# A change to a kernel

A Trainium2 kernel in raw Bass. Each change is traced through the code before it is run; then its result is given, and at the end why.

## The inputs

The reference program's inputs, by name, type and shape:

~~~text
x: float32 [1250, 512]
src: int32 [21250]
dst: int32 [21250]
L0_gnn_eps: float32 []
L0_gnn_W1: float32 [512, 1024]
L0_gnn_b1: float32 [1024]
L0_gnn_g1: float32 [1024]
L0_gnn_be1: float32 [1024]
L0_gnn_W2: float32 [1024, 512]
L0_gnn_b2: float32 [512]
L0_gnn_g2: float32 [512]
L0_gnn_be2: float32 [512]
L1_gnn_W1: float32 [512, 256]
L1_gnn_b1: float32 [256]
L1_gnn_W2: float32 [256, 512]
L1_gnn_b2: float32 [512]
~~~

## The kernel

This version passes the check below. Parts that the changes do not touch are left out, as marked.

~~~python
from contextlib import ExitStack
import concourse.bass as bass
from concourse import mybir
from concourse.alu_op_type import AluOpType as ALU
F32 = mybir.dt.float32
F32R = mybir.dt.float32r
BF16 = mybir.dt.bfloat16
I32 = mybir.dt.int32
ACT = mybir.ActivationFunctionType
AX_X = mybir.AxisListType.X
P = 128
EPS = 1e-5
BANK = 512
def cdiv(a, b):
    return -(-a // b)
def gnn_kernel(nc, x, src, dst, eps, w1, b1, g1, be1, w2, b2, g2, be2, lw1, lb1, lw2, lb2, out, a_spill):
    N, D = x.shape
    (E,) = src.shape
    H = w1.shape[1]
    L = lw1.shape[1]
    NT = cdiv(N, P)
    rows = [min(P, N - P * k) for k in range(NT)]
    DT, HT, LT = D // P, H // P, L // P
    WIN = 10
    NW = N // WIN
    RUN = 2 * P
    WG = 5
    NG = NW // WG
    KEYS = NT * WIN
    GCOLS = WG * KEYS
    ER = NW
    EC = E // ER
    assert N % WIN == 0 and NW % WG == 0 and E % ER == 0 and GCOLS <= BANK and NW <= P
    CH = [(0, 250), (250, 750), (750, 1250)]
    CHG = [5, 15, 25]
    assert CH[-1][1] == N and all(g * WG * WIN == c[1] for g, c in zip(CHG, CH))
    last_order = [1, 2, 0]
    BT = HT + DT
    BIG = 4096.0
    ctx = ExitStack()
    with ctx:
        def sem(name):
            return ctx.enter_context(nc.semaphore(name))
        base = cdiv(nc.sbuf_base, 64) * 64
        KB = 1024
# ... lines 46 to 48 left out
        R_W = R_W1S + DT * H * 4
        assert R_W >= R_H0 + 2 * DT * N * 4
        R_HOT = R_W + 32 * KB
        R_MISC = R_HOT + 2 * cdiv(N * 4, 64) * 64
        cursor = [R_MISC]
        def at(name, shape, dt, offset):
            return nc.alloc_sbuf_tensor_at(name, shape, dt, offset=offset)
        def misc(name, shape, dt):
            n = 4 if dt != BF16 else 2
            for s in shape[1:]:
                n *= s
            o = cursor[0]
            cursor[0] += cdiv(n, 32) * 32
            return at(name, shape, dt, o)
        xs = at("xs", [P, NT, D], F32, R_X)
        w1s = at("w1s", [P, DT, H], F32, R_W1S)
# ... lines 65 to 67 left out
        AT = at("AT", [P, NT, N], F32R, R_AT)
        h0h = [at(f"h0h{c}", [P, DT, c1 - c0], F32R, R_H0 + 2 * DT * c0 * 4) for c, (c0, c1) in enumerate(CH)]
        h0l = [at(f"h0l{c}", [P, DT, c1 - c0], F32R, R_H0 + DT * (c0 + c1) * 4) for c, (c0, c1) in enumerate(CH)]
        wh = at("wh", [P, HT, DT * P], F32R, R_W)
# ... lines 72 to 84 left out
        A = [at("A0", [P, 8, N], F32R, R_X2), at("A1", [P, NT - 8, N], F32R, R_AT)]
# ... lines 86 to 89 left out
        nodes = at("nodes", [P, N], F32, R_H0)
# ... lines 91 to 93 left out
        gen_0 = at("gen_0", [P, BANK], BF16, R_H0 + 10 * KB)
        TMP = [R_W]
        def tmp(name, shape, dt):
            o = TMP[0]
            TMP[0] += cdiv(shape[1] * 4, 32) * 32
            return at(name, shape, dt, o)
        dst_i = tmp("dst_i", [P, EC], I32)
        src_i = tmp("src_i", [P, EC], I32)
        dst_f = tmp("dst_f", [P, EC + 1], F32)
# ... lines 103 to 105 left out
        after = tmp("after", [P, NW], F32)
        below = tmp("below", [P, NW], F32)
        edge_row = tmp("edge_row", [P, NW], F32)
        less = tmp("less", [P, EC], F32)
        lo_n = tmp("lo_n", [P, 3], F32)
# ... lines 111 to 122 left out
        n_out = tmp("n_out", [P, 1], F32)
        par_r = tmp("par_r", [P, P], F32)
        ident = misc("ident", [P, P], F32)
# ... lines 126 to 128 left out
        win_col = misc("win_col", [P, 1], F32)
        ones = misc("ones", [P, 1], F32)
        one_r = misc("one_r", [1, P], F32R)
        flag = misc("flag", [1, 1], I32)
        eps_in = misc("eps_in", [P, 1], F32)
        eps1 = misc("eps1", [P, 1], F32)
        diag = misc("diag", [P, P], F32)
        epsc = misc("epsc", [P, 1], F32)
        par = misc("par", [P, 3 * BT], F32)
# ... lines 138 to 160 left out
        ps = ctx.enter_context(nc.psum_tensor("ps", [P, 8, BANK], F32))
        dst_in, prev_in, src_in, eps_in_s, par_in, lb1_in, b2_in = (
            sem(n) for n in ("dst_in", "prev_in", "src_in", "eps_in_s", "par_in", "lb1_in", "b2_in"))
        x_in, x_in2, w1_in, w2_in, lw_in, x_again = (sem(n) for n in ("x_in", "x_in2", "w1_in", "w2_in", "lw_in", "x_again"))
        stored = sem("stored")
        spilled = [sem(f"spilled{i}") for i in range(len(stage))]
        A_in = [sem(f"A_in{i}") for i in range(cdiv(NT, 2))]
        prev_set, const, ident_set = sem("prev_set"), sem("const"), sem("ident_set")
        dve = sem("dve")
        pool = sem("pool")
        rowsel, rowed, start_set, run_d_in, run_s_in = (
            sem(n) for n in ("rowsel", "rowed", "start_set", "run_d_in", "run_s_in"))
        keys_set, keys_T, counted, flag_set, par_T, par_set, diag_set = (
            sem(n) for n in ("keys_set", "keys_T", "counted", "flag_set", "par_T", "par_set", "diag_set"))
        xh_set, xl_set, w1h_set, w1l_set = (sem(n) for n in ("xh_set", "xl_set", "w1h_set", "w1l_set"))
        hot, built, AT_set = sem("hot"), sem("built"), sem("AT_set")
        gen_hot, gen_used, gen_sum, gen_copied = (
            sem(n) for n in ("gen_hot", "gen_used", "gen_sum", "gen_copied"))
        h0_sum, h0h_set, h0l_set = sem("h0_sum"), sem("h0h_set"), sem("h0l_set")
# ... lines 180 to 190 left out
        y_sum, ln2_mean, ln2_var, ln2_std, ln2_aff, out_even, out_odd = (
            sem(n) for n in ("y_sum", "ln2_mean", "ln2_var", "ln2_std", "ln2_aff", "out_even", "out_odd"))
        full = P * (N // P)
        def zbank(t, n):
            return 2 + 3 * (t % 2) + n
        def a1(part, kt):
            return part[kt // (HT // 2)][:, kt % (HT // 2), :]
        def a_rows(k):
            return A[0][:, k, :] if k < 8 else A[1][:, k - 8, :]
        AQ = cdiv(N, BANK)
        NJ = NT * AQ
        JT = 6
        assert NJ % JT == 0 and NJ // JT <= HT // 2 + 1 and NJ % len(stage) == 0
        VB = cdiv(LT * N, BANK)
# ... lines 205 to 215 left out
        def v_needed(k):
            return 1 + max(v_order.index(f // BANK) for m in range(LT)
                           for f in (m * N + P * k, m * N + P * k + rows[k] - 1))
        def part_cols(j):
            q = j % AQ
            return q * BANK, min(N, (q + 1) * BANK)
        def part_out(j):
            c0, c1 = part_cols(j)
            r = rows[j // AQ]
            return stage[j % len(stage)][0:r, 0:c1 - c0], ps[0:r, j % 2, 0:c1 - c0]
        NI = len(CH) * DT
# ... lines 227 to 237 left out
        def _(sp):
            sp.dma_start(dst_i[0:ER, :], dst.rearrange("(p f) -> p f", p=ER)).then_inc(dst_in, 16)
            sp.wait_ge(prev_set, 1)
            with nc.allow_non_contiguous_dma("one column of the edge rows"):
                sp.dma_start(prev_i[1:ER, :], dst.rearrange("(p f) -> p f", p=ER)[0:ER - 1, EC - 1:EC]
                             ).then_inc(prev_in, 16)
            sp.dma_start(src_i[0:ER, :], src.rearrange("(p f) -> p f", p=ER)).then_inc(src_in, 16)
            sp.dma_start(lb1r[:, :], lb1.rearrange("(o d) -> o d", o=1)).then_inc(lb1_in, 16)
            sp.wait_ge(run_d_in, 16)
            half = NT // 2
            sp.dma_start(xs[:, 0:half, :], x[0:half * P, :].rearrange("(t p) d -> p t d", p=P)).then_inc(x_in, 16)
            sp.dma_start(xs[:, half:NT - 1, :], x[half * P:full, :].rearrange("(t p) d -> p t d", p=P)
                         ).then_inc(x_in2, 16)
            sp.dma_start(xs[0:rows[-1], NT - 1, :], x[full:N, :]).then_inc(x_in2, 16)
            sp.dma_start(w1s[:, :, :], w1.rearrange("(k p) n -> p k n", p=P)).then_inc(w1_in, 16)
            sp.dma_start(b2_all[:, :], lb2.rearrange("(o d) -> o d", o=1).broadcast_to([P, D])).then_inc(b2_in, 16)
            sp.wait_ge(h0_sum, NI)
            sp.dma_start(w2s[:, :, :], w2.rearrange("(k p) n -> p k n", p=P)).then_inc(w2_in, 16)
            for j in range(NJ):
                sp.wait_ge((A_act, A_dve)[j % 2], j // 2 + 1)
                kd = j // AQ
                c0, c1 = part_cols(j)
                sp.dma_start(a_spill[P * kd:P * kd + rows[kd], c0:c1], part_out(j)[0]
                             ).then_inc(spilled[j % len(stage)], 16)
            sp.wait_ge(z_sum, HT)
            sp.dma_start(lws[:, :, :], lw1.rearrange("(k p) n -> p k n", p=P)).then_inc(lw_in, 16)
            sp.dma_start(lw2s[:, :, :], lw2.rearrange("(k p) n -> p k n", p=P)).then_inc(lw_in, 16)
            for i in range(len(stage)):
                sp.wait_ge(spilled[i], 16 * (NJ // len(stage)))
            sp.wait_ge(w2h_set, HT)
            sp.wait_ge(w2l_set, HT)
            sp.dma_start(xs[:, 0:NT - 1, :], x[0:full, :].rearrange("(t p) d -> p t d", p=P)).then_inc(x_again, 16)
            sp.dma_start(xs[0:rows[-1], NT - 1, :], x[full:N, :]).then_inc(x_again, 16)
            sp.wait_ge(a1_first_used, 1)
            for i, k in enumerate(range(0, NT, 2)):
                if k == 8:
                    sp.wait_ge(z_part, len(CH))
                if rows[k + 1] == P:
                    sp.dma_start(A[0][:, k:k + 2, :].bitcast(F32), a_spill[P * k:P * k + 2 * P, :].rearrange(
                        "(t p) n -> p t n", p=P)).then_inc(A_in[i], 16)
                else:
                    sp.dma_start(a_rows(k).bitcast(F32), a_spill[P * k:P * k + P, :]).then_inc(A_in[i], 16)
                    sp.dma_start(a_rows(k + 1)[0:rows[k + 1], :].bitcast(F32), a_spill[P * k + P:N, :]).then_inc(A_in[i], 16)
            for k in range(NT):
                sp.wait_ge((out_even, out_odd)[k % 2], k // 2 + 1)
                sp.dma_start(out[P * k:P * k + rows[k], :], xs[0:rows[k], k, :]).then_inc(stored, 16)
            sp.wait_ge(stored, 16 * NT)
            sp.wait_ge(src_in, 16)
        @block.gpsimd
        def _(pl):
            n = [0]
            def link(ins):
                n[0] += 1
                ins.then_inc(pool, 1)
                pl.wait_ge(pool, n[0])
            nc.gpsimd.memset(prev_i[:, :], -1).then_inc(prev_set, 1)
            nc.gpsimd.iota(win_row[:, :], pattern=[[WIN, NW]], base=0, channel_multiplier=0,
                           allow_small_or_imprecise_dtypes=True).then_inc(const, 1)
            nc.gpsimd.iota(win_col[:, :], pattern=[[0, 1]], base=0, channel_multiplier=WIN,
                           allow_small_or_imprecise_dtypes=True).then_inc(const, 1)
            nc.gpsimd.memset(dst_f[:, EC:EC + 1], float(EC)).then_inc(const, 1)
            nc.gpsimd.memset(ones[:, :], 1.0).then_inc(const, 1)
            nc.gpsimd.iota(iota2[:, :, :], pattern=[[1, P], [0, 2]], base=0, channel_multiplier=0,
                           allow_small_or_imprecise_dtypes=True).then_inc(const, 1)
            link(nc.gpsimd.memset(ident[:, :], 0.0))
            nc.gpsimd.affine_select(out=ident[:, :], in_=ident[:, :], compare_op=ALU.not_equal, fill=1.0,
                                    base=0, pattern=[[-1, P]], channel_multiplier=1).then_inc(ident_set, 1)
            nc.gpsimd.memset(epsc[:, :], EPS).then_inc(const, 1)
            nc.gpsimd.memset(one_r[:, :].bitcast(F32), 1.0).then_inc(const, 1)
            pl.wait_ge(start_set, 1)
            nc.gpsimd.indirect_dma_start(run_d[0:NW, :], None, dst.rearrange("(e o) -> e o", o=1),
                                         bass.IndirectOffsetOnAxis(ap=start_i[0:NW, :], axis=0)).then_inc(run_d_in, 16)
            nc.gpsimd.indirect_dma_start(run_s[0:NW, :], None, src.rearrange("(e o) -> e o", o=1),
                                         bass.IndirectOffsetOnAxis(ap=start_i[0:NW, :], axis=0)).then_inc(run_s_in, 16)
            nc.gpsimd.iota(nodes[:, :], pattern=[[1, N]], base=0, channel_multiplier=0,
                           allow_small_or_imprecise_dtypes=True).then_inc(const, 1)
            nc.gpsimd.memset(gen_0[:, :], 0.0).then_inc(const, 1)
            for k in range(NT):
                pl.wait_ge(xh_set, k + 1)
                nc.gpsimd.tensor_tensor(xl[0:rows[k], k, :], xs[0:rows[k], k, :],
                                        xh[0:rows[k], k, :].bitcast(F32), ALU.subtract).then_inc(xl_set, 1)
            pl.wait_ge(w1h_set, 1)
            for d in range(DT):
                nc.gpsimd.tensor_tensor(wl[:, :, d * P:d * P + P], w1s[:, d, :].rearrange("p (m c) -> p m c", c=P),
                                        wh[:, :, d * P:d * P + P].bitcast(F32), ALU.subtract).then_inc(w1l_set, 1)
            pl.wait_ge(h0_sum, NI)
            for k in range(NT):
                own = AT[0:rows[k], k, P * k:P * k + rows[k]]
                nc.gpsimd.tensor_tensor(own, own.bitcast(F32), ident[0:rows[k], 0:rows[k]], ALU.add
                                        ).then_inc(loops_set, 1)
            for t in range(HT):
                pl.wait_ge(w2h_set, t + 1)
                nc.gpsimd.tensor_tensor(wl[:, t, :], w2s[:, t, :], wh[:, t, :].bitcast(F32),
                                        ALU.subtract).then_inc(w2l_set, 1)
                if t < HT - 1:
                    pl.wait_ge(a1h_set, t + 1)
                    nc.gpsimd.tensor_tensor(a1(a1l, t), a32[t % 2][:, :], a1(a1h, t).bitcast(F32),
                                            ALU.subtract).then_inc(a1l_set, 1)
            pl.wait_ge(lwh_set, 3)
            nc.gpsimd.tensor_tensor(lw1l[:, :, :], lws[:, :, :], lw1h[:, :, :].bitcast(F32),
                                    ALU.subtract).then_inc(lwl_set, 1)
# ... lines 339 to 342 left out
            def u_low(k):
                pl.wait_ge(uh_set, k + 1)
                nc.gpsimd.tensor_tensor(ul[0:rows[k], k, :], u32[0:rows[k], k % 2, :],
                                        uh[0:rows[k], k, :].bitcast(F32), ALU.subtract).then_inc(ul_set, 1)
            for k in range(NT):
                u_low(k)
            for k in range(0, NT, 2):
                pl.wait_ge(ln2_aff, k + 1)
                r = rows[k]
                nc.gpsimd.tensor_scalar(xs[0:r, k, :], xs[0:r, k, :], ln_r[0:r, k, 0:1], ln_r[0:r, k, 1:2],
                                        ALU.mult, ALU.add).then_inc(out_even, 1)
        @block.scalar
        def _(act):
            for r, (v, t) in enumerate(((b1, HT), (g1, HT), (be1, HT), (b2, DT), (g2, DT), (be2, DT))):
                r0 = r * HT if r < 3 else 3 * HT + (r - 3) * DT
                act.dma_start(par_r[r0:r0 + t, :], v.rearrange("(t p) -> t p", p=P)).then_inc(par_in, 16)
            act.dma_start(eps_in[:, :], eps.rearrange("(o d) -> o d", o=1).broadcast_to([P, 1])).then_inc(eps_in_s, 16)
            for k in range(NT):
                if k == 0:
                    act.wait_ge(x_in, 16)
                if k == NT // 2:
                    act.wait_ge(x_in2, 32)
                nc.scalar.activation(xh[0:rows[k], k, :], xs[0:rows[k], k, :], ACT.Copy).then_inc(xh_set, 1)
            def group_out(g):
                act.wait_ge(built, g + 1)
                nc.scalar.activation(
                    AT[:, :, g * WG * WIN:(g + 1) * WG * WIN].rearrange("p k (w d) -> p k w d", w=WG),
                    ps[:, g % 2, 0:GCOLS].rearrange("p (w k d) -> p k w d", w=WG, k=NT), ACT.Copy
                ).then_inc(AT_set, 1)
            def h0_high(i):
                c, d = divmod(i, DT)
                c0, c1 = CH[c]
                act.wait_ge(h0_sum, i + 1)
                if i == NI - DT:
                    act.wait_ge(w1l_set, DT)
                nc.scalar.activation(h0h[c][:, d, :], ps[:, 2 + i % 6, 0:c1 - c0], ACT.Copy).then_inc(h0h_set, 1)
            act.wait_ge(flag_set, 1)
            bad = act.value_load(flag[0:1, 0:1], min_val=0, max_val=1)
            with act.If(bad == 0):
                for g in range(NG):
                    group_out(g)
                    if g == 8:
                        act.wait_ge(w1_in, 16)
                        nc.scalar.activation(wh[:, :, :].rearrange("p m (k c) -> p k m c", c=P),
                                             w1s[:, :, :].rearrange("p k (m c) -> p k m c", c=P),
                                             ACT.Copy).then_inc(w1h_set, 1)
                    for i in items_after[g]:
                        h0_high(i)
            with act.Else():
                act.wait_ge(AT_set, NG)
                act.wait_ge(w1_in, 16)
                nc.scalar.activation(wh[:, :, :].rearrange("p m (k c) -> p k m c", c=P),
                                     w1s[:, :, :].rearrange("p k (m c) -> p k m c", c=P),
                                     ACT.Copy).then_inc(w1h_set, 1)
                for i in range(NI - DT):
                    h0_high(i)
            for i in range(NI - DT, NI):
# ... lines 400 to 416 left out
            def w2_high(t):
                act.wait_ge(z_sum, t + 1)
                if t == 0:
                    act.wait_ge(w2_in, 16)
                nc.scalar.activation(wh[:, t, :], w2s[:, t, :], ACT.Copy).then_inc(w2h_set, 1)
            def A_out(j):
                act.wait_ge(A_T, j + 1)
                if j >= len(stage):
                    act.wait_ge(spilled[j % len(stage)], 16 * (j // len(stage)))
                o, i = part_out(j)
                nc.scalar.activation(o, i, ACT.Copy).then_inc(A_act, 1)
# ... lines 428 to 455 left out
            def ln_root(k):
                act.wait_ge(ln_var, k + 1)
                r = rows[k]
                nc.scalar.activation(ln_std[0:r, k:k + 1], ln_mv[0:r, k, 1:2], ACT.Sqrt,
                                     bias=epsc[0:r, :]).then_inc(ln_std_s, 1)
            def ln_apply(k):
                act.wait_ge(ln_aff, k + 1)
                r = rows[k]
                nc.scalar.activation(xs[0:r, k, :], xs[0:r, k, :], ACT.Identity, bias=ln_r[0:r, k, 1:2],
                                     scale=ln_r[0:r, k, 0:1]).then_inc(x1_set, 1)
            def xt_high(k):
                r = rows[k]
                act.wait_ge(x1_T, k + 1)
                if k == 0:
                    act.wait_ge(lwl_set, 3)
                if k >= 2:
                    act.wait_ge(u_sum, k - 1)
                nc.scalar.activation(xth[:, k % 2, :].rearrange("p (d c) -> p d c", c=P)[:, :, 0:r],
                                     ps[:, 1, :].rearrange("p (d c) -> p d c", c=P)[:, :, 0:r],
                                     ACT.Copy).then_inc(xth_set, 1)
            def u_relu(k):
                r = rows[k]
                act.wait_ge(u_sum, k + 1)
                if k >= 2:
                    act.wait_ge(ul_set, k - 1)
                nc.scalar.activation(u32[0:r, k % 2, :], ps[0:r, 2, 0:L], ACT.Relu).then_inc(u32_set, 1)
                act.wait_ge(u32_set, k + 1)
                nc.scalar.activation(uh[0:r, k, :], u32[0:r, k % 2, :], ACT.Copy).then_inc(uh_set, 1)
# ... lines 484 to 498 left out
            def ln2_root(k):
                act.wait_ge(ln2_mean, k + 1)
                if k == 0:
                    act.wait_ge(ul_set, NT)
                    act.wait_ge(u_sum, NT)
                r = rows[k]
                nc.scalar.activation(sq[k % 2][0:r, :], xs[0:r, k, :], ACT.Square, bias=ln_m[0:r, k, 1:2],
                                     accum_out=ln_q[0:r, k:k + 1]).then_inc(ln2_var, 1)
                act.wait_ge(ln2_var, k + 1)
                nc.scalar.activation(ln_std[0:r, k:k + 1], ln_q[0:r, k:k + 1], ACT.Sqrt,
                                     bias=epsc[0:r, :], scale=1.0 / D).then_inc(ln2_std, 1)
            def ln2_apply(k):
                act.wait_ge(ln2_aff, k + 1)
                r = rows[k]
                nc.scalar.activation(xs[0:r, k, :], xs[0:r, k, :], ACT.Identity, bias=ln_r[0:r, k, 1:2],
                                     scale=ln_r[0:r, k, 0:1]).then_inc(out_odd, 1)
# ... lines 515 to 520 left out
        def _(v):
            n = [0]
            def link(ins):
                n[0] += 1
                ins.then_inc(dve, 1)
                v.wait_ge(dve, n[0])
            v.wait_ge(dst_in, 16)
            v.wait_ge(const, 3)
            link(nc.vector.tensor_copy(dst_f[0:ER, 0:EC], dst_i[0:ER, :]))
            v.wait_ge(prev_in, 16)
# ... lines 531 to 533 left out
            nc.vector.tensor_tensor(edge_row[0:ER, :], after[0:ER, :], below[0:ER, :],
                                    ALU.subtract).then_inc(rowsel, 1)
            v.wait_ge(rowed, 1)
            link(nc.vector.tensor_scalar(less[0:NW, :], ps[0:NW, 2, 0:EC], win_col[0:NW, 0:1], 0.0, ALU.is_lt,
                                         ALU.add, accum_out=lo_n[0:NW, 0:1]))
            link(nc.vector.tensor_tensor(lo_n[0:NW, 1:2], lo_n[0:NW, 0:1], ps[0:NW, 2, EC:EC + 1], ALU.add))
            link(nc.vector.tensor_scalar(lo_n[0:NW, 2:3], lo_n[0:NW, 1:2], float(E - RUN), 0.0, ALU.min, ALU.max))
            nc.vector.tensor_copy(start_i[0:NW, :], lo_n[0:NW, 2:3]).then_inc(start_set, 1)
            v.wait_ge(eps_in_s, 16)
            v.wait_ge(ident_set, 1)
            link(nc.vector.tensor_scalar(eps1[:, :], eps_in[:, :], 1.0, None, ALU.add))
            nc.vector.tensor_scalar(diag[:, :], ident[:, :], eps1[:, 0:1], None, ALU.mult).then_inc(diag_set, 1)
            v.wait_ge(par_T, 1)
            nc.vector.tensor_copy(par[:, :], ps[:, 4, 0:3 * BT]).then_inc(par_set, 1)
            v.wait_ge(run_d_in, 16)
            link(nc.vector.tensor_scalar(off[0:NW, :], run_d[0:NW, :], win_col[0:NW, 0:1], None, ALU.subtract))
            nc.vector.tensor_scalar(over[0:NW, :], off[0:NW, :], float(WIN), BIG, ALU.is_ge, ALU.mult).then_inc(dve, 1)
            n[0] += 1
            link(nc.vector.tensor_scalar(under[0:NW, :], off[0:NW, :], 0.0, BIG, ALU.is_lt, ALU.mult))
# ... lines 553 to 555 left out
            v.wait_ge(run_s_in, 16)
            nc.vector.tensor_scalar(hi_i[0:NW, :], run_s[0:NW, :], 7, None, ALU.logical_shift_right).then_inc(dve, 1)
            nc.vector.tensor_scalar(lo_i[0:NW, :], run_s[0:NW, :], P - 1, None, ALU.bitwise_and).then_inc(dve, 1)
            n[0] += 2
            v.wait_ge(dve, n[0] - 1)
            nc.vector.scalar_tensor_tensor(out=key[0:NW, :], in0=hi_i[0:NW, :], scalar=float(WIN),
                                           in1=key0[0:NW, :], op0=ALU.mult, op1=ALU.add).then_inc(keys_set, 1)
            v.wait_ge(dve, n[0])
            nc.vector.tensor_copy(lo_f[0:NW, :], lo_i[0:NW, :]).then_inc(keys_set, 1)
            v.wait_ge(keys_T, 1)
            q = ps[:, 3, 0:4 * NW].rearrange("p (a c w) -> p a w c", a=2, c=2)
            link(nc.vector.tensor_copy(keyT[:, :, :], q[:, 0]))
            link(nc.vector.tensor_copy(loT[:, :, :], q[:, 1]))
            v.wait_ge(counted, 1)
            nc.vector.tensor_scalar(flag[0:1, :], ps[0:1, 5, 0:1], BIG * (NW * RUN - E), None,
                                    ALU.not_equal).then_inc(flag_set, 1)
            def one_hots(g):
                if g >= 2:
                    v.wait_ge(built, g - 1)
                w = slice(g * WG, (g + 1) * WG)
                nc.vector.tensor_tensor(
                    hot_s[g % 2][:, :, :, :], iota2[:, None, :, :].broadcast_to([P, WG, P, 2]),
                    loT[:, w, None, :].broadcast_to([P, WG, P, 2]), ALU.is_equal).then_inc(hot, 1)
                nc.vector.tensor_tensor(
                    hot_k[g % 2][:, :, :, :], iota2[:, None, 0:KEYS, :].broadcast_to([P, WG, KEYS, 2]),
                    keyT[:, w, None, :].broadcast_to([P, WG, KEYS, 2]), ALU.is_equal).then_inc(hot, 1)
            def h0_low(i):
                c, d = divmod(i, DT)
                c0, c1 = CH[c]
                v.wait_ge(h0h_set, i + 1)
                nc.vector.tensor_tensor(h0l[c][:, d, :], ps[:, 2 + i % 6, 0:c1 - c0],
                                        h0h[c][:, d, :].bitcast(F32), ALU.subtract).then_inc(h0l_set, 1)
            EARLY = 2
            for g in range(EARLY):
# ... lines 590 to 650 left out
            def A_out(j):
                v.wait_ge(A_T, j + 1)
                if j >= len(stage):
                    v.wait_ge(spilled[j % len(stage)], 16 * (j // len(stage)))
                o, i = part_out(j)
                nc.vector.tensor_copy(o, i).then_inc(A_dve, 1)
            v.wait_ge(loops_set, NT)
            def degree(k):
                nc.vector.tensor_reduce(deg1[:, k:k + 1], AT[:, k, :].bitcast(F32), AX_X, ALU.add).then_inc(deg_set, 1)
# ... lines 660 to 673 left out
            def ln_stats(k):
                r = rows[k]
                v.wait_ge(h2_T, k + 1)
                link(nc.vector.scalar_tensor_tensor(out=xs[0:r, k, :], in0=xs[0:r, k, :], scalar=2.0,
                                                    in1=ps[0:r, 0, :], op0=ALU.mult, op1=ALU.add))
                link(nc.vector.bn_stats(ln_s[0:r, k, :], xs[0:r, k, :]))
                nc.vector.bn_aggr(ln_mv[0:r, k, :], ln_s[0:r, k, :]).then_inc(ln_var, 1)
            def ln_scale(k, root, done):
                r = rows[k]
                v.wait_ge(root, k + 1)
                link(nc.vector.reciprocal(ln_r[0:r, k, 0:1], ln_std[0:r, k:k + 1]))
                nc.vector.scalar_tensor_tensor(out=ln_r[0:r, k, 1:2], in0=ln_mv[0:r, k, 0:1], scalar=-1.0,
                                               in1=ln_r[0:r, k, 0:1], op0=ALU.mult, op1=ALU.mult).then_inc(done, 1)
            def xt_low(k):
                r = rows[k]
                v.wait_ge(xth_set, k + 1)
                nc.vector.tensor_tensor(xtl[:, k % 2, :].rearrange("p (d c) -> p d c", c=P)[:, :, 0:r],
                                        ps[:, 1, :].rearrange("p (d c) -> p d c", c=P)[:, :, 0:r],
                                        xth[:, k % 2, :].rearrange("p (d c) -> p d c", c=P)[:, :, 0:r].bitcast(F32),
                                        ALU.subtract).then_inc(xtl_set, 1)
# ... lines 694 to 700 left out
            def base(k):
                r = rows[k]
                v.wait_ge(x1_T, k + 1)
                nc.vector.scalar_tensor_tensor(out=xs[0:r, k, :], in0=b2_all[0:r, :], scalar=deg1[0:r, k:k + 1],
                                               in1=xs[0:r, k, :], op0=ALU.mult, op1=ALU.add).then_inc(base_set, 1)
# ... lines 706 to 714 left out
            def ln2_sum(k):
                r = rows[k]
                v.wait_ge(y_sum, k + 1)
                link(nc.vector.tensor_tensor_reduce(out=xs[0:r, k, :], in0=ps[0:r, k % V0, :], in1=xs[0:r, k, :],
                                                    scale=1.0, scalar=0.0, op0=ALU.add, op1=ALU.add,
                                                    accum_out=ln_m[0:r, k, 0:1]))
                nc.vector.tensor_scalar(ln_m[0:r, k, 1:2], ln_m[0:r, k, 0:1], -1.0 / D, None,
                                        ALU.mult).then_inc(ln2_mean, 1)
            def ln2_scale(k):
                r = rows[k]
                v.wait_ge(ln2_std, k + 1)
                link(nc.vector.reciprocal(ln_r[0:r, k, 0:1], ln_std[0:r, k:k + 1]))
                nc.vector.tensor_tensor(ln_r[0:r, k, 1:2], ln_m[0:r, k, 1:2], ln_r[0:r, k, 0:1],
                                        ALU.mult).then_inc(ln2_aff, 1)
# ... lines 729 to 735 left out
        def _(pe):
            mm = nc.tensor.matmul
            pe.wait_ge(rowsel, 1)
            mm(ps[0:NW, 2, 0:EC], edge_row[0:ER, :], dst_f[0:ER, 0:EC], start=True, stop=True)
            mm(ps[0:NW, 2, EC:EC + 1], below[0:ER, :], dst_f[0:ER, EC:EC + 1], start=True, stop=True).then_inc(rowed, 1)
            pe.wait_ge(ident_set, 1)
            pe.wait_ge(par_in, 6 * 16)
            nc.tensor.transpose(ps[:, 4, 0:3 * BT], par_r[0:3 * BT, :], ident[0:3 * BT, 0:3 * BT]).then_inc(par_T, 1)
            pe.wait_ge(keys_set, 2)
            for a, s in enumerate((key, lo_f)):
                for c in range(2):
                    o = (2 * a + c) * NW
                    last = nc.tensor.transpose(ps[:, 3, o:o + NW], s[0:NW, c * P:c * P + P], ident[0:NW, 0:NW])
            last.then_inc(keys_T, 1)
            pe.wait_ge(const, 5)
            mm(ps[0:1, 5, 0:1], n_out[0:NW, :], ones[0:NW, :], start=True, stop=True).then_inc(counted, 1)
            def build(g):
                pe.wait_ge(hot, 2 * g + 2)
                if g >= 2:
                    pe.wait_ge(AT_set, g - 1)
                for w in range(WG):
                    for c in range(2):
                        last = mm(ps[:, g % 2, w * KEYS:(w + 1) * KEYS], hot_s[g % 2][:, w, :, c],
                                  hot_k[g % 2][:, w, :, c], start=(c == 0), stop=(c == 1))
                last.then_inc(built, 1)
            RING = 6
            def own(i):
                c, d = divmod(i, DT)
                c0, c1 = CH[c]
                if i >= RING:
                    pe.wait_ge(h0l_set, i - RING + 1)
                for k in range(c0 // P, cdiv(c1, P)):
                    a, b = max(c0, P * k), min(c1, P * k + P)
                    mm(ps[:, 2 + i % RING, a - c0:b - c0], xs[0:rows[k], k, d * P:d * P + P],
                       diag[0:rows[k], a - P * k:b - P * k], start=(a == c0), stop=False, skip_group_check=True)
            def aggregate(i, k):
                c, d = divmod(i, DT)
                c0, c1 = CH[c]
                r = rows[k]
                o = ps[:, 2 + i % 6, 0:c1 - c0]
                if k == 0:
                    if i >= RING:
                        own(i)
                    pe.wait_ge(AT_set, CHG[c])
                if i == 0:
                    pe.wait_ge(xl_set, k + 1)
                for j, part in enumerate((xh, xl)):
                    last = mm(o, part[0:r, k, d * P:d * P + P], AT[0:r, k, c0:c1], start=False,
                              stop=(k == NT - 1 and j == 1), skip_group_check=True)
                if k == NT - 1:
                    last.then_inc(h0_sum, 1)
            for g in range(2):
                build(g)
            pe.wait_ge(diag_set, 1)
            pe.wait_ge(par_set, 1)
            pe.wait_ge(flag_set, 1)
            pe.wait_ge(x_in, 16)
            pe.wait_ge(x_in2, 32)
            for i in range(RING):
                own(i)
            bad = pe.value_load(flag[0:1, 0:1], min_val=0, max_val=1)
            with pe.If(bad == 0):
                for g in range(NG):
# ... lines 799 to 802 left out
            with pe.Else():
                with pe.Fori(0, NT) as h:
# ... lines 805 to 809 left out
                    with pe.Fori(0, EC) as f:
                        pe.wait_ge(gen_hot, (h * EC + f) * 2 + 2)
                        for c, (c0, c1) in enumerate(CH):
                            last = mm(ps[:, 2 + c, 0:c1 - c0], gen_s[0:ER, :], gen_d[0:ER, c0:c1], start=False,
# ... lines 814 to 816 left out
                        last = mm(ps[:, 2 + c, 0:c1 - c0], gen_0[0:ER, 0:P], gen_0[0:ER, 0:c1 - c0], start=False,
                                  stop=True, skip_group_check=True)
                    last.then_inc(gen_sum, 1)
                for i in range(RING):
                    own(i)
                for u in units[0:(len(CH) - 1) * per]:
                    aggregate(*u)
            for u in tail_units:
                aggregate(*u)
            def A_rows(j):
                kd, q = divmod(j, AQ)
                pe.wait_ge(loops_set, kd + 1)
                if j >= 2:
                    pe.wait_ge((A_act, A_dve)[j % 2], j // 2)
                for ks in range(4 * q, min(NT, 4 * q + 4)):
                    o = (ks - 4 * q) * P
                    last = nc.tensor.transpose(ps[0:rows[kd], j % 2, o:o + rows[ks]],
                                               AT[0:rows[ks], ks, P * kd:P * kd + rows[kd]].bitcast(F32),
                                               ident[0:rows[ks], 0:rows[ks]])
                last.then_inc(A_T, 1)
            pe.wait_ge(w1l_set, DT)
            pair_at = [(1, DT - 1), (2, DT // 2 - 1), (2, DT - 1)]
            for t in range(HT):
                if t >= 2:
                    pe.wait_ge(act_set, 2 * t - 2)
                for c, (c0, c1) in enumerate(CH):
                    if t == 0:
                        pe.wait_ge(h0l_set, max(DT * (c + 1), 7 + c))
                    for d in range(DT):
                        for j, (w, h) in enumerate(((wh, h0h), (wl, h0h), (wh, h0l))):
# ... lines 847 to 851 left out
                            j0 = t * JT + 2 * pair_at.index((c, d))
                            for j in range(j0, min(NJ, j0 + 2)):
                                A_rows(j)
            half = HT // 2
            runs = [(t, 0, HT) for t in range(HT, BT - 2)]
            runs += [(t, k0, k0 + half) for k0 in (0, half) for t in (BT - 2, BT - 1)]
            def hidden2(t, k, j, c):
                w, a = ((wh, a1h), (wl, a1h), (wh, a1l))[j]
                c0, c1 = CH[c]
                return mm(ps[:, zbank(t, c), 0:c1 - c0], w[:, k, (t - HT) * P:(t - HT + 1) * P], a1(a, k)[:, c0:c1],
                          start=(k == 0 and j == 0), stop=(k == HT - 1 and j == 2))
# ... lines 863 to 886 left out
            def h2_rows(k):
                r = rows[k]
                if k < 2:
                    assert CH[0][1] >= P
                    pe.wait_ge(act_set, 2 * BT - 1 + k)
                if k >= 1:
                    pe.wait_ge(ln_var, k)
                for m in range(DT):
                    last = nc.tensor.transpose(ps[0:r, 0, m * P:m * P + P], h2[:, m, P * k:P * k + r], ident[:, :])
                last.then_inc(h2_T, 1)
            def x1_cols(k):
                r = rows[k]
                pe.wait_ge(x1_set, k + 1)
                if k >= 1:
                    pe.wait_ge(xtl_set, k)
                for d in range(DT):
                    last = nc.tensor.transpose(ps[:, 1, d * P:d * P + r], xs[0:r, k, d * P:d * P + P],
                                               ident[0:r, 0:r])
                last.then_inc(x1_T, 1)
# ... lines 906 to 924 left out
                def product(m, j, b, c0, c1):
                    f = m * N - b * BANK
                    return mm(ps[:, V0 + b, f + c0:f + c1], (uh, ul)[j][0:r, k, m * P:m * P + P], a_rows(k)[0:r, c0:c1],
                              start=(k == 0 and j == 0 and v_first[b] == m), stop=(k == NT - 1 and j == 1),
                              skip_group_check=True)
# ... lines 930 to 962 left out
_INS = ["x", "src", "dst", "L0_gnn_eps", "L0_gnn_W1", "L0_gnn_b1", "L0_gnn_g1", "L0_gnn_be1", "L0_gnn_W2",
        "L0_gnn_b2", "L0_gnn_g2", "L0_gnn_be2", "L1_gnn_W1", "L1_gnn_b1", "L1_gnn_W2", "L1_gnn_b2"]
def kernel(**inputs):
# ... lines 966 to 970 left out
    for name in _INS:
        a = np.ascontiguousarray(inputs[name]).reshape(np.shape(inputs[name]) or (1,))
        arrays[f"in_{name}"] = a
        args.append(nc.dram_tensor(f"in_{name}", a.shape, mybir.dt.from_np(a.dtype), kind="ExternalInput").ap())
    n, d = inputs["x"].shape
    args.append(nc.dram_tensor("out_0", (n, d), F32, kind="ExternalOutput").ap())
    args.append(nc.dram_tensor("a_spill", (n, n), F32, kind="Internal").ap())
# ... lines 978 to 981 left out
~~~

## The check

Each version is built for the chip and then run in the instruction-level simulator with its race detector on. The run must end, and the outputs must be finite and agree with the reference within bounds. A version can fail by a data race, a semaphore race, a deadlock, NaN or inf, wrong values, a read of memory that it has not written, or a refusal by the build. The simulator fills memory that was never written with NaN and refuses most reads of bytes that still belong to an earlier tile. The race detector takes semaphore waits and drains, with what follows from them, as order. Queue order serves between TensorE's matmuls and transposes, except in the row-tile case below; on another engine it does not order a compute instruction's write after an earlier compute instruction's read, whatever the distance. It also counts as data races, when nothing orders them, two engines on one PSUM bank and 32-partition quadrant, reads included; two matmuls from different row tiles of one tiling mode into one bank and quadrant; and two Pool instructions in which different Q7 cores both read or both write the same 16 partitions, the cores being counted from each operand's start partition. A wait on an engine's compute instruction covers its earlier compute instructions. Most reads of SBUF or PSUM bytes last written under another tensor's name are refused, padding included.

## Change 1, to the kernel above

~~~diff
--- before.py
+++ after.py
@@ -131,6 +131,7 @@
         one_r = misc("one_r", [1, P], F32R)
         flag = misc("flag", [1, 1], I32)
         eps_in = misc("eps_in", [P, 1], F32)
+        asked = misc("asked", [1, 1], F32)
         eps1 = misc("eps1", [P, 1], F32)
         diag = misc("diag", [P, P], F32)
         epsc = misc("epsc", [P, 1], F32)
@@ -165,6 +166,7 @@
         stored = sem("stored")
         spilled = [sem(f"spilled{i}") for i in range(len(stage))]
         A_in = [sem(f"A_in{i}") for i in range(cdiv(NT, 2))]
+        runs_asked = sem("runs_asked")
         prev_set, const, ident_set = sem("prev_set"), sem("const"), sem("ident_set")
         dve = sem("dve")
         pool = sem("pool")
@@ -191,6 +193,8 @@
         y_sum, ln2_mean, ln2_var, ln2_std, ln2_aff, out_even, out_odd = (
             sem(n) for n in ("y_sum", "ln2_mean", "ln2_var", "ln2_std", "ln2_aff", "out_even", "out_odd"))
         full = P * (N // P)
+        half = NT // 2
+        RING = 6
         def zbank(t, n):
             return 2 + 3 * (t % 2) + n
         def a1(part, kt):
@@ -241,11 +245,10 @@
             with nc.allow_non_contiguous_dma("one column of the edge rows"):
                 sp.dma_start(prev_i[1:ER, :], dst.rearrange("(p f) -> p f", p=ER)[0:ER - 1, EC - 1:EC]
                              ).then_inc(prev_in, 16)
+            sp.dma_start(xs[:, 0:half, :], x[0:half * P, :].rearrange("(t p) d -> p t d", p=P)).then_inc(x_in, 16)
             sp.dma_start(src_i[0:ER, :], src.rearrange("(p f) -> p f", p=ER)).then_inc(src_in, 16)
             sp.dma_start(lb1r[:, :], lb1.rearrange("(o d) -> o d", o=1)).then_inc(lb1_in, 16)
-            sp.wait_ge(run_d_in, 16)
-            half = NT // 2
-            sp.dma_start(xs[:, 0:half, :], x[0:half * P, :].rearrange("(t p) d -> p t d", p=P)).then_inc(x_in, 16)
+            sp.wait_ge(runs_asked, 1)
             sp.dma_start(xs[:, half:NT - 1, :], x[half * P:full, :].rearrange("(t p) d -> p t d", p=P)
                          ).then_inc(x_in2, 16)
             sp.dma_start(xs[0:rows[-1], NT - 1, :], x[full:N, :]).then_inc(x_in2, 16)
@@ -309,15 +312,16 @@
                                          bass.IndirectOffsetOnAxis(ap=start_i[0:NW, :], axis=0)).then_inc(run_d_in, 16)
             nc.gpsimd.indirect_dma_start(run_s[0:NW, :], None, src.rearrange("(e o) -> e o", o=1),
                                          bass.IndirectOffsetOnAxis(ap=start_i[0:NW, :], axis=0)).then_inc(run_s_in, 16)
-            nc.gpsimd.iota(nodes[:, :], pattern=[[1, N]], base=0, channel_multiplier=0,
-                           allow_small_or_imprecise_dtypes=True).then_inc(const, 1)
-            nc.gpsimd.memset(gen_0[:, :], 0.0).then_inc(const, 1)
+            nc.gpsimd.memset(asked[:, :], 0.0).then_inc(runs_asked, 1)
             for k in range(NT):
                 pl.wait_ge(xh_set, k + 1)
                 nc.gpsimd.tensor_tensor(xl[0:rows[k], k, :], xs[0:rows[k], k, :],
                                         xh[0:rows[k], k, :].bitcast(F32), ALU.subtract).then_inc(xl_set, 1)
-            pl.wait_ge(w1h_set, 1)
+            nc.gpsimd.iota(nodes[:, :], pattern=[[1, N]], base=0, channel_multiplier=0,
+                           allow_small_or_imprecise_dtypes=True).then_inc(const, 1)
+            nc.gpsimd.memset(gen_0[:, :], 0.0).then_inc(const, 1)
             for d in range(DT):
+                pl.wait_ge(w1h_set, d + 1)
                 nc.gpsimd.tensor_tensor(wl[:, :, d * P:d * P + P], w1s[:, d, :].rearrange("p (m c) -> p m c", c=P),
                                         wh[:, :, d * P:d * P + P].bitcast(F32), ALU.subtract).then_inc(w1l_set, 1)
             pl.wait_ge(h0_sum, NI)
@@ -357,10 +361,10 @@
                 r0 = r * HT if r < 3 else 3 * HT + (r - 3) * DT
                 act.dma_start(par_r[r0:r0 + t, :], v.rearrange("(t p) -> t p", p=P)).then_inc(par_in, 16)
             act.dma_start(eps_in[:, :], eps.rearrange("(o d) -> o d", o=1).broadcast_to([P, 1])).then_inc(eps_in_s, 16)
-            for k in range(NT):
+            def x_high(k):
                 if k == 0:
                     act.wait_ge(x_in, 16)
-                if k == NT // 2:
+                if k == half:
                     act.wait_ge(x_in2, 32)
                 nc.scalar.activation(xh[0:rows[k], k, :], xs[0:rows[k], k, :], ACT.Copy).then_inc(xh_set, 1)
             def group_out(g):
@@ -369,6 +373,11 @@
                     AT[:, :, g * WG * WIN:(g + 1) * WG * WIN].rearrange("p k (w d) -> p k w d", w=WG),
                     ps[:, g % 2, 0:GCOLS].rearrange("p (w k d) -> p k w d", w=WG, k=NT), ACT.Copy
                 ).then_inc(AT_set, 1)
+            def w1_high(d):
+                if d == 0:
+                    act.wait_ge(w1_in, 16)
+                nc.scalar.activation(wh[:, :, d * P:d * P + P], w1s[:, d, :].rearrange("p (m c) -> p m c", c=P),
+                                     ACT.Copy).then_inc(w1h_set, 1)
             def h0_high(i):
                 c, d = divmod(i, DT)
                 c0, c1 = CH[c]
@@ -376,24 +385,25 @@
                 if i == NI - DT:
                     act.wait_ge(w1l_set, DT)
                 nc.scalar.activation(h0h[c][:, d, :], ps[:, 2 + i % 6, 0:c1 - c0], ACT.Copy).then_inc(h0h_set, 1)
+            for k in range(half):
+                x_high(k)
             act.wait_ge(flag_set, 1)
             bad = act.value_load(flag[0:1, 0:1], min_val=0, max_val=1)
             with act.If(bad == 0):
                 for g in range(NG):
                     group_out(g)
-                    if g == 8:
-                        act.wait_ge(w1_in, 16)
-                        nc.scalar.activation(wh[:, :, :].rearrange("p m (k c) -> p k m c", c=P),
-                                             w1s[:, :, :].rearrange("p k (m c) -> p k m c", c=P),
-                                             ACT.Copy).then_inc(w1h_set, 1)
+                    if half + g < NT:
+                        x_high(half + g)
+                    if g >= 8 and g % 2 == 0 and (g - 8) // 2 < DT:
+                        w1_high((g - 8) // 2)
                     for i in items_after[g]:
                         h0_high(i)
             with act.Else():
+                for k in range(half, NT):
+                    x_high(k)
                 act.wait_ge(AT_set, NG)
-                act.wait_ge(w1_in, 16)
-                nc.scalar.activation(wh[:, :, :].rearrange("p m (k c) -> p k m c", c=P),
-                                     w1s[:, :, :].rearrange("p k (m c) -> p k m c", c=P),
-                                     ACT.Copy).then_inc(w1h_set, 1)
+                for d in range(DT):
+                    w1_high(d)
                 for i in range(NI - DT):
                     h0_high(i)
             for i in range(NI - DT, NI):
@@ -534,9 +544,9 @@
             nc.vector.tensor_tensor(edge_row[0:ER, :], after[0:ER, :], below[0:ER, :],
                                     ALU.subtract).then_inc(rowsel, 1)
             v.wait_ge(rowed, 1)
-            link(nc.vector.tensor_scalar(less[0:NW, :], ps[0:NW, 2, 0:EC], win_col[0:NW, 0:1], 0.0, ALU.is_lt,
+            link(nc.vector.tensor_scalar(less[0:NW, :], ps[0:NW, 0, 0:EC], win_col[0:NW, 0:1], 0.0, ALU.is_lt,
                                          ALU.add, accum_out=lo_n[0:NW, 0:1]))
-            link(nc.vector.tensor_tensor(lo_n[0:NW, 1:2], lo_n[0:NW, 0:1], ps[0:NW, 2, EC:EC + 1], ALU.add))
+            link(nc.vector.tensor_tensor(lo_n[0:NW, 1:2], lo_n[0:NW, 0:1], ps[0:NW, 0, EC:EC + 1], ALU.add))
             link(nc.vector.tensor_scalar(lo_n[0:NW, 2:3], lo_n[0:NW, 1:2], float(E - RUN), 0.0, ALU.min, ALU.max))
             nc.vector.tensor_copy(start_i[0:NW, :], lo_n[0:NW, 2:3]).then_inc(start_set, 1)
             v.wait_ge(eps_in_s, 16)
@@ -544,7 +554,7 @@
             link(nc.vector.tensor_scalar(eps1[:, :], eps_in[:, :], 1.0, None, ALU.add))
             nc.vector.tensor_scalar(diag[:, :], ident[:, :], eps1[:, 0:1], None, ALU.mult).then_inc(diag_set, 1)
             v.wait_ge(par_T, 1)
-            nc.vector.tensor_copy(par[:, :], ps[:, 4, 0:3 * BT]).then_inc(par_set, 1)
+            nc.vector.tensor_copy(par[:, :], ps[:, 1, 0:3 * BT]).then_inc(par_set, 1)
             v.wait_ge(run_d_in, 16)
             link(nc.vector.tensor_scalar(off[0:NW, :], run_d[0:NW, :], win_col[0:NW, 0:1], None, ALU.subtract))
             nc.vector.tensor_scalar(over[0:NW, :], off[0:NW, :], float(WIN), BIG, ALU.is_ge, ALU.mult).then_inc(dve, 1)
@@ -563,11 +573,11 @@
             v.wait_ge(dve, n[0])
             nc.vector.tensor_copy(lo_f[0:NW, :], lo_i[0:NW, :]).then_inc(keys_set, 1)
             v.wait_ge(keys_T, 1)
-            q = ps[:, 3, 0:4 * NW].rearrange("p (a c w) -> p a w c", a=2, c=2)
+            q = ps[:, 0, 0:4 * NW].rearrange("p (a c w) -> p a w c", a=2, c=2)
             link(nc.vector.tensor_copy(keyT[:, :, :], q[:, 0]))
             link(nc.vector.tensor_copy(loT[:, :, :], q[:, 1]))
             v.wait_ge(counted, 1)
-            nc.vector.tensor_scalar(flag[0:1, :], ps[0:1, 5, 0:1], BIG * (NW * RUN - E), None,
+            nc.vector.tensor_scalar(flag[0:1, :], ps[0:1, 1, 0:1], BIG * (NW * RUN - E), None,
                                     ALU.not_equal).then_inc(flag_set, 1)
             def one_hots(g):
                 if g >= 2:
@@ -736,19 +746,33 @@
         def _(pe):
             mm = nc.tensor.matmul
             pe.wait_ge(rowsel, 1)
-            mm(ps[0:NW, 2, 0:EC], edge_row[0:ER, :], dst_f[0:ER, 0:EC], start=True, stop=True)
-            mm(ps[0:NW, 2, EC:EC + 1], below[0:ER, :], dst_f[0:ER, EC:EC + 1], start=True, stop=True).then_inc(rowed, 1)
+            mm(ps[0:NW, 0, 0:EC], edge_row[0:ER, :], dst_f[0:ER, 0:EC], start=True, stop=True)
+            mm(ps[0:NW, 0, EC:EC + 1], below[0:ER, :], dst_f[0:ER, EC:EC + 1], start=True, stop=True).then_inc(rowed, 1)
             pe.wait_ge(ident_set, 1)
             pe.wait_ge(par_in, 6 * 16)
-            nc.tensor.transpose(ps[:, 4, 0:3 * BT], par_r[0:3 * BT, :], ident[0:3 * BT, 0:3 * BT]).then_inc(par_T, 1)
+            nc.tensor.transpose(ps[:, 1, 0:3 * BT], par_r[0:3 * BT, :], ident[0:3 * BT, 0:3 * BT]).then_inc(par_T, 1)
+            def own(i, k0=0, k1=NT):
+                c, d = divmod(i, DT)
+                c0, c1 = CH[c]
+                if i >= RING:
+                    pe.wait_ge(h0l_set, i - RING + 1)
+                for k in range(max(k0, c0 // P), min(k1, cdiv(c1, P))):
+                    a, b = max(c0, P * k), min(c1, P * k + P)
+                    mm(ps[:, 2 + i % RING, a - c0:b - c0], xs[0:rows[k], k, d * P:d * P + P],
+                       diag[0:rows[k], a - P * k:b - P * k], start=(a == c0), stop=False, skip_group_check=True)
+            pe.wait_ge(diag_set, 1)
+            pe.wait_ge(x_in, 16)
+            for i in range(RING):
+                own(i, 0, half)
+            pe.wait_ge(par_set, 1)
             pe.wait_ge(keys_set, 2)
             for a, s in enumerate((key, lo_f)):
                 for c in range(2):
                     o = (2 * a + c) * NW
-                    last = nc.tensor.transpose(ps[:, 3, o:o + NW], s[0:NW, c * P:c * P + P], ident[0:NW, 0:NW])
+                    last = nc.tensor.transpose(ps[:, 0, o:o + NW], s[0:NW, c * P:c * P + P], ident[0:NW, 0:NW])
             last.then_inc(keys_T, 1)
             pe.wait_ge(const, 5)
-            mm(ps[0:1, 5, 0:1], n_out[0:NW, :], ones[0:NW, :], start=True, stop=True).then_inc(counted, 1)
+            mm(ps[0:1, 1, 0:1], n_out[0:NW, :], ones[0:NW, :], start=True, stop=True).then_inc(counted, 1)
             def build(g):
                 pe.wait_ge(hot, 2 * g + 2)
                 if g >= 2:
@@ -758,27 +782,19 @@
                         last = mm(ps[:, g % 2, w * KEYS:(w + 1) * KEYS], hot_s[g % 2][:, w, :, c],
                                   hot_k[g % 2][:, w, :, c], start=(c == 0), stop=(c == 1))
                 last.then_inc(built, 1)
-            RING = 6
-            def own(i):
-                c, d = divmod(i, DT)
-                c0, c1 = CH[c]
-                if i >= RING:
-                    pe.wait_ge(h0l_set, i - RING + 1)
-                for k in range(c0 // P, cdiv(c1, P)):
-                    a, b = max(c0, P * k), min(c1, P * k + P)
-                    mm(ps[:, 2 + i % RING, a - c0:b - c0], xs[0:rows[k], k, d * P:d * P + P],
-                       diag[0:rows[k], a - P * k:b - P * k], start=(a == c0), stop=False, skip_group_check=True)
             def aggregate(i, k):
                 c, d = divmod(i, DT)
                 c0, c1 = CH[c]
-                r = rows[k]
-                o = ps[:, 2 + i % 6, 0:c1 - c0]
+                o = ps[:, 2 + i % RING, 0:c1 - c0]
                 if k == 0:
                     if i >= RING:
                         own(i)
                     pe.wait_ge(AT_set, CHG[c])
+                    if i < RING:
+                        own(i, half)
                 if i == 0:
                     pe.wait_ge(xl_set, k + 1)
+                r = rows[k]
                 for j, part in enumerate((xh, xl)):
                     last = mm(o, part[0:r, k, d * P:d * P + P], AT[0:r, k, c0:c1], start=False,
                               stop=(k == NT - 1 and j == 1), skip_group_check=True)
@@ -786,13 +802,7 @@
                     last.then_inc(h0_sum, 1)
             for g in range(2):
                 build(g)
-            pe.wait_ge(diag_set, 1)
-            pe.wait_ge(par_set, 1)
             pe.wait_ge(flag_set, 1)
-            pe.wait_ge(x_in, 16)
-            pe.wait_ge(x_in2, 32)
-            for i in range(RING):
-                own(i)
             bad = pe.value_load(flag[0:1, 0:1], min_val=0, max_val=1)
             with pe.If(bad == 0):
                 for g in range(NG):
@@ -817,8 +827,9 @@
                         last = mm(ps[:, 2 + c, 0:c1 - c0], gen_0[0:ER, 0:P], gen_0[0:ER, 0:c1 - c0], start=False,
                                   stop=True, skip_group_check=True)
                     last.then_inc(gen_sum, 1)
+                pe.wait_ge(AT_set, NG)
                 for i in range(RING):
-                    own(i)
+                    own(i, 0, half)
                 for u in units[0:(len(CH) - 1) * per]:
                     aggregate(*u)
             for u in tail_units:
@@ -852,9 +863,9 @@
                             j0 = t * JT + 2 * pair_at.index((c, d))
                             for j in range(j0, min(NJ, j0 + 2)):
                                 A_rows(j)
-            half = HT // 2
+            mid = HT // 2
             runs = [(t, 0, HT) for t in range(HT, BT - 2)]
-            runs += [(t, k0, k0 + half) for k0 in (0, half) for t in (BT - 2, BT - 1)]
+            runs += [(t, k0, k0 + mid) for k0 in (0, mid) for t in (BT - 2, BT - 1)]
             def hidden2(t, k, j, c):
                 w, a = ((wh, a1h), (wl, a1h), (wh, a1l))[j]
                 c0, c1 = CH[c]
~~~

### Trace

1. The diff in order, no judgement:
 - `asked = misc("asked", [1, 1], F32)` and the semaphore `runs_asked` are new. `half` and `RING` move up a scope.
 - SP: the load of `xs[:, 0:half, :]` moves before the `src_i` load. `wait_ge(run_d_in, 16)` becomes `wait_ge(runs_asked, 1)` before the second half.
 - Pool: `memset(asked)` is added after the gathers. The `nodes` iota and the `gen_0` memset move behind the `xl` loop. `w1h_set` is awaited as d + 1.
 - ACT: `x_high` is split into a first half before the flag and a second half between the `group_out` calls. `w1_high(d)` is split by d. The Else branch follows suit.
 - DVE and PE: row sums and key transposes move to bank 0, and `par` and the count move to bank 1.
 - PE: `own` gains k0 and k1. The first half runs early, the second inside `aggregate`. The Else branch gains `wait_ge(AT_set, NG)`. `half` in the hidden layer becomes `mid`.

2. Sizes. NW = 125 and N = 1250, so NT = 10, KEYS = 100, GCOLS = 500 and NG = 25. The last row tile has 98 rows and `half` = 5. `h2_rows` fills at most one bank with DT * P columns. DT = 4 is taken below, which also matches `NI - DT` lying past the ring of 6.

3. `asked`: [1, 1] F32 takes 32 bytes in `misc`. Pool may write SBUF, nothing reads the tile, and `runs_asked` has one incrementer. SP waits for it once. The growth is negligible.

4. SP order. Does the early `x_in` load depend on anything still to come? It only needs `prev_set`, which is Pool's first instruction. `runs_asked` needs `start_set`, hence `rowed`, hence `dst_in` and `prev_in`, all issued earlier. No cycle appears.

5. Banks 0 and 1. PE writes bank 0 after `rowsel`, and DVE reads it for `less` and `lo_n` after `rowed`. PE writes bank 0 again only after `wait_ge(keys_set, 2)`, and those DVE increments follow the reads. Bank 1: `par_T`, the copy with `par_set`, `wait_ge(par_set, 1)`, then the count matmul. `build(0)` waits hot >= 2 and `build(1)` hot >= 4. `one_hots` comes after the `keyT`/`loT` copies and the flag read on DVE, so a wait on `hot` covers those reads. Both banks are ordered.

6. Early `own(i, 0, 5)` for i = 0..5 writes banks 2..7. Bank 2 holds nothing else any longer. For i = 0..3, c = 0, k runs 0..1; k = 0 has a = 0 = c0 and starts. For i = 4, 5, c = 1, k runs 1..4 with a start at a = 250. The later call `own(i, 5)` gives an empty range for chunk 0. For i = 4, 5 it gives k = 5, columns 640-250..750-250 = 390..500 with start=False. The Trainium skill (PSUM page) states that a starting matmul clears the bits of the whole bank on its quadrants, so those columns are overwritten, or added to where an aggregate has already written. The sum is right either way.

7. Is `wait_ge(x_in2, 32)`, dropped from PE, replaced? On the fast path the second half is read after AT_set >= 5. `group_out(4)` follows `x_high(5)` on ACT, which waited for x_in2 >= 32. Items i >= 6 come later still. In the Else branch AT_set comes from left-out lines. If they wait for `nodes` through `const`, that increment now follows xh_set = 10 and so x_in2. The rest is unseen.

8. ACT and PE waits on each other. Trip g = 0: `group_out(0)` needs built 1, then `x_high(5)`. Trip g = 4: `x_high(9)` gives xh_set = 10. Aggregates need AT_set >= 5, reached at g = 4, and xl_set up to 10. `w1_high(d)` runs at g = 8, 10, 12, 14, four calls for DT = 4. `h0_high(8)` waits for `w1l_set` at 4, and w1h_set = 4 is reached at g = 14, before the loop ends. As i = 8 is handled after the If, no cycle shows.

9. `wh` pieces: `w1_high(d)` copies `w1s[:, d, :]` to `wh[:, :, d*P:]`, and Pool reads the same slice after w1h_set >= d + 1. Shapes [P, HT, P] agree.

10. The moved Pool writes. `nodes` lies at R_H0, 1250 * 4 = 5000 bytes. `gen_0` lies at R_H0 + 10240..11264. `h0h[0]` starts at R_H0 + 0 with 4 * 250 * 4 = 4000 bytes, and `h0l[0]` fills 4000..8000. `h0h[1]` fills 8000..16000, its d = 1 slice being 10000..12000. So `nodes` shares bytes with `h0h[0]` and `h0l[0]`, and `gen_0` with `h0h[1]`.

11. What orders those Pool writes before `h0_high(0)`? Before the change, iota and memset preceded every `xl` subtract. The chain xl_set >= 10 (PE, `aggregate(0, 9)`), h0_sum >= 1, `h0_high(0)` therefore covered them. After it, Pool runs xl k = 9 and only then `iota(nodes)` and `memset(gen_0)`. PE may pass xl_set >= 10 with the iota unfinished, issue two matmuls and raise h0_sum to 1. ACT then writes `h0h[0][:, 0, :]`.

12. Could another wait close this? `h0_high(0)` waits for h0_sum only; `w1l_set` is awaited only at i = 8. The PE waits of `build`, `own` and `aggregate` are hot, AT_set, h0l_set and xl_set. PE's last printed `const` wait is 5, while `nodes` and `gen_0` raise it to 8 and 9. Left-out DVE lines might wait for const 9. Ahead of the first one-hots that would be a deadlock, since the second-half `x_high` needs `built`. No printed line gives the fast path such an order.

13. Forecast. The banks, the split `own` and the dropped x_in2 wait look sound. The moved `nodes` iota is an unordered write beside ACT's write of `h0h[0]`, two engines on the same SBUF bytes, and `gen_0` beside `h0h[1]` is a second case. The race detector should report this first; corrupted values would only be a consequence. The remaining doubt is an unseen wait on `const`.

Verdict before the run: it fails with a data race (chance of passing: 12 in 100).

### Result

The version failed with a data race.

~~~text
RaceCondition: Single-core race (core 0)
WRITE(h0h0_55) without proper synchronization with prior op WRITE(nodes_86) which is Pool instruction #29, but this WRITE is only synchronized with Pool instructions through #28.
Prior Instruction I-314 :  PL Iota out=[dt.float32@nodes_86_set:[[1250, 128], [1, 1250]]] pattern=[[1, 1250]] base=0 channel_multiplier=0  update:S[const]++1
Current Instruction I-449 : ACT Activation wait:S[h0_sum]>=1 out=[dt.float32r@h0h0_55_set:[[1000, 128], [1, 250]]] in=[dt.float32@ps_set+1024:[[4096, 128], [1, 250]], 0, 1, 0] func=ActivationFunctionType.Copy  update:S[h0h_set]++1
~~~

## Trying a fix

Steps 10 and 11 found this fault. WRITE(nodes_86) is the `nodes` iota, Pool #29, now behind the ten `xl` subtracts; WRITE(h0h0_55) is `h0_high(0)`, whose `h0_sum` >= 1 reaches Pool only through #28, the tenth subtract. Both writes must precede the loop again.

~~~diff
--- before.py
+++ after.py
@@ -314,11 +314,11 @@
                                          bass.IndirectOffsetOnAxis(ap=start_i[0:NW, :], axis=0)).then_inc(run_s_in, 16)
             nc.gpsimd.memset(asked[:, :], 0.0).then_inc(runs_asked, 1)
+            nc.gpsimd.iota(nodes[:, :], pattern=[[1, N]], base=0, channel_multiplier=0,
+                           allow_small_or_imprecise_dtypes=True).then_inc(const, 1)
+            nc.gpsimd.memset(gen_0[:, :], 0.0).then_inc(const, 1)
             for k in range(NT):
                 pl.wait_ge(xh_set, k + 1)
                 nc.gpsimd.tensor_tensor(xl[0:rows[k], k, :], xs[0:rows[k], k, :],
                                         xh[0:rows[k], k, :].bitcast(F32), ALU.subtract).then_inc(xl_set, 1)
-            nc.gpsimd.iota(nodes[:, :], pattern=[[1, N]], base=0, channel_multiplier=0,
-                           allow_small_or_imprecise_dtypes=True).then_inc(const, 1)
-            nc.gpsimd.memset(gen_0[:, :], 0.0).then_inc(const, 1)
             for d in range(DT):
                 pl.wait_ge(w1h_set, d + 1)
~~~

`xl_set` >= 10 again covers both the iota and the `gen_0` memset, so `h0_sum` orders them before every write of `h0h` and `h0l`. The order of `const` increments and the early `runs_asked` signal stay. No semaphore or byte is added. The risk is a fault hidden behind the first: the split `w1_high`, the late `own` pieces, or the general branch, whose dropped `x_in2` wait likely rests on `xl_set` from item 0. These look ordered. Chance of passing: 85 in 100.

The patched version passed the check.

The patched version passed, so the moved writes were the fault, and the patch cures it; it was not run on a chip. It gives up one part of the change: both writes stand ahead of the `xl` loop again. "Both writes must precede the loop again" is too strong: a wait on `const` before `h0_high(0)` writes would order them too. The forecast's reading of the general branch guessed at left-out lines.

## Why change 1 failed

The rule that decides the case comes from the check: semaphore waits and drains, with what follows from them, give order, and a wait on an engine's compute instruction covers its earlier compute instructions, not its later ones. Before the change both scratch writes stood ahead of the `xl` loop, so the PE wait on the last subtract covered them.

A chip would be exposed too: the Trainium skill (the big picture) says that engines run in parallel, synchronize only through semaphores, and that unsynced access to the same memory is a real hazard. The iota could put node numbers over aggregated features; not run.

The trace in hindsight. The forecast was right, and step 11 decided it. The message's row of 1000 elements for `h0h[0]` confirms the assumed DT = 4 of step 2. The race settles step 12's doubt for the fast path: no left-out wait orders the iota before `h0_high(0)` there. Step 6 is too broad where it says that bank 2 holds nothing else any longer: in the Else branch the matmuls into `ps[:, 2 + c, 0:c1 - c0]` still use banks 2 to 4, and the repeated `own(i, 0, half)` starts the sums again there.

The second case named in step 13, `gen_0` at 10240 to 11264 against the d = 1 slice of `h0h[1]` at 10000 to 12000, is not in the message. The patched version does not have it, since the memset is back ahead of the `xl` loop too. Step 7's Else branch rested on left-out lines; the message says nothing of it.

To carry over. When a write to scratch that shares bytes with a later buffer is moved down its engine's queue, find which instruction's semaphore the later writer really waits on, and check that the moved write still comes at or before it, or that another wait orders the two.
